# A change to a kernel

A Trainium2 kernel in raw Bass. Each change is traced through the code before it is run; then its result is given, and at the end why.

## The inputs

From the reference program:

~~~python
kernel_name = 'mk_xattn_ffn_d4_seqx_r4_09db22'
~~~

The reference program's inputs, by name, type and shape:

~~~text
x: float32 [4, 512, 256]
ctx_1024: float32 [4, 64, 256]
L0_xattn_Wq: float32 [256, 256]
L0_xattn_bq: float32 [256]
L0_xattn_Wkv: float32 [256, 512]
L0_xattn_bkv: float32 [512]
L0_xattn_Wo: float32 [256, 256]
L0_xattn_bo: float32 [256]
L0_ffn_router_w: float32 [256, 8]
L0_ffn_gate_proj: float32 [8, 256, 704]
L0_ffn_up_proj: float32 [8, 256, 704]
L0_ffn_down_proj: float32 [8, 704, 256]
L1_xattn_fm_w: float32 [16, 16]
L1_xattn_fm_b: float32 [16]
L1_xattn_fc_w: float32 [256, 512]
L1_xattn_fc_b: float32 [256]
L1_ffn_w_ln1: float32 [256]
L1_ffn_w_ln2: float32 [256]
L1_ffn_W_kvd: float32 [256, 64]
L1_ffn_W_qd: float32 [256, 64]
L1_ffn_W_ku: float32 [64, 128]
L1_ffn_W_qu: float32 [64, 128]
L1_ffn_W_vu: float32 [64, 256]
L1_ffn_W_ropeq: float32 [64, 128]
L1_ffn_W_ropek: float32 [256, 128]
L1_ffn_W_o: float32 [256, 256]
L1_ffn_Wg_s: float32 [256, 256]
L1_ffn_Wu_s: float32 [256, 256]
L1_ffn_Wd_s: float32 [256, 256]
L1_ffn_Wg_r: float32 [7, 256, 256]
L1_ffn_Wu_r: float32 [7, 256, 256]
L1_ffn_Wd_r: float32 [7, 256, 256]
L1_ffn_W_router: float32 [256, 7]
L1_ffn_routing_bias: float32 [7]
L2_ffn_w_gate: float32 [704, 256]
L2_ffn_w_up: float32 [704, 256]
L2_ffn_w_down: float32 [256, 704]
L3_xattn_w_q: float32 [256, 256]
L3_xattn_b_q: float32 [256]
L3_xattn_w_k: float32 [256, 256]
L3_xattn_b_k: float32 [256]
L3_xattn_w_v: float32 [256, 256]
L3_xattn_b_v: float32 [256]
L3_xattn_w_o: float32 [256, 256]
L3_xattn_b_o: float32 [256]
L3_ffn_Wg: float32 [256, 8]
L3_ffn_W1: float32 [8, 256, 512]
L3_ffn_W2: float32 [8, 256, 512]
L3_ffn_W3: float32 [8, 512, 256]
~~~

## The kernel

This version passes the check below. Parts that the changes do not touch are left out, as marked.

~~~python
from contextlib import ExitStack
import numpy as np
import concourse.bass as bass
from concourse import mybir
ALU = mybir.AluOpType
ACT = mybir.ActivationFunctionType
F32 = mybir.dt.float32
BF16 = mybir.dt.bfloat16
I32 = mybir.dt.int32
U32 = mybir.dt.uint32
AX_X = mybir.AxisListType.X
P = 128
B, S, D = 4, 512, 256
T = B * S // P
# ... lines 15 to 17 left out
H, HD = 16, 16
# ... lines 19 to 22 left out
NE = 8
TOP = 2
LN_EPS, RMS_EPS, L2_EPS = 1e-5, 1e-5, 1e-12
ROUTED = (TOP * B * S + NE * (P - 1)) // P
# ... lines 27 to 30 left out
def _constants():
    p = np.arange(P)
    parts = {
# ... lines 34 to 40 left out
        "pick": (p[:, None] % (2 * KC) == np.arange(2 * KC)[None, :]) & (p[:, None] % (2 * HD) < 3 * 2 * KC),
        "sumto": (np.arange(2 * HD)[None, None, :] % 8 == 2 * np.arange(4)[None, :, None] + p[:, None, None] // L).reshape(P, -1),
        "spread": ((p[:, None, None] % 32) == 2 * np.arange(4)[None, :, None] + np.arange(2 * HD)[None, None, :] // HD).reshape(P, -1),
        "iota8": np.tile(np.arange(NE), (P, 1)),
        "full": np.tile(np.arange(T) * P, (P, 1)),
        "iotab": np.tile(np.arange(ROUTED), (P, 1)),
        "tri8": np.tile((np.arange(NE)[None, :] < np.arange(NE)[:, None]).ravel(), (P, 1)),
# ... lines 48 to 53 stand in the diff
    inv = np.float32(1.0) / np.float32(10000.0) ** (np.arange(0, HH, 2, dtype=np.float32) / np.float32(HH))
    freqs = np.arange(S, dtype=np.float32)[None, :] * inv[r % (HH // 2)][:, None].astype(np.float32)
    parts["cos"] = np.cos(freqs)
    parts["sin"] = np.sin(freqs)
# ... lines 58 to 61 left out
    return np.concatenate([np.asarray(v, np.float32) for v in parts.values()], axis=1)
def positive(n):
    return not isinstance(n, int) or n > 0
def within(n, count):
    return n if isinstance(n, int) else n.with_bounds(min_val=0, max_val=count - 1)
class Semaphores:
# ... lines 68 to 74 left out
    def __call__(self, name):
        self.made.append(self.nc.alloc_semaphore(f"{self.tag}_{name}"))
        return self.made[-1]
def bcast(ap, axis, n):
    ap = ap.unsqueeze(axis)
    shape = list(ap.shape)
    shape[axis] = n
    return ap.broadcast_to(shape)
# ... lines 83 to 86 left out
def build(nc, ctx, ins, out):
    def sb(name, shape, dt=F32):
        return ctx.enter_context(nc.sbuf_tensor(name, shape, dt))
    consts = sb("consts", [P, ins["consts"].shape[1]])
    def const(k):
        return consts[:, CONST[k][0]:CONST[k][1]]
# ... lines 93 to 100 left out
    st6 = sb("stats", [P, T, 6])
    eps = sb("eps", [P, 1])
    ident_h = sb("ident_h", [P, P], BF16)
    causal_h = sb("causal_h", [P, P], BF16)
# ... lines 105 to 110 stand in the diff
    rows_in = [pool_sem(f"rows_in{j}") for j in range(2)]
    rows_got = [pool_sem(f"rows_got{r}") for r in range(RING)]
    rows_out = [pool_sem(f"rows_out{j}") for j in range(2)]
# ... lines 114 to 122 left out
    def rows(name, n_in, n_out):
# ... lines 124 to 173 left out
    with ExitStack() as st:
        sem = Semaphores(nc, st, "p")
        loaded, made, tr_done, tr_copied, prep = (sem(n) for n in (
# ... lines 177 to 180 left out
        with nc.Block() as block:
            FIRST = 7
            @block.sync
            def _(sp):
                sp.dma_start(consts[:], ins["consts"]).then_inc(loaded, 16)
                sp.dma_start(x[:], ins["x"].rearrange("b (t p) d -> p (b t) d", p=P)).then_inc(loaded, 16)
                sp.dma_start(ctx_load[:], ins["ctx_1024"].rearrange("b l d -> (b l) d")
                             .rearrange("(k p) d -> p k d", p=P)).then_inc(loaded, 16)
                sp.dma_start(ctx_tok[:], ins["ctx_1024"].rearrange("b l d -> l b d")).then_inc(loaded, 16)
                sp.dma_start(w.fmb_row[:], ins["L1_xattn_fm_b"].partition_broadcast(P)).then_inc(loaded, 16)
                sp.dma_start(fm_rows[:], ins["L1_xattn_fm_wT"]).then_inc(loaded, 16)
                sp.dma_start(w.fmb[:], ins["L1_xattn_fm_b8"]).then_inc(loaded, 16)
                for dst, src in loads[0:first_loads]:
                    sp.dma_start(dst, src).then_inc(weights_loaded[0], 16)
            @block.vector
            def _(dve):
# ... lines 197 to 202 left out
                nc.vector.tensor_copy(before_h[:], const("before")).then_inc(prep, 1)
                nc.vector.tensor_copy(ones_h[:], ones).then_inc(prep, 1)
                dve.wait_ge(made, 1)
                for quarter in range(4):
                    rows = slice(quarter * 2 * HD, (quarter + 1) * 2 * HD)
# ... lines 208 to 218 left out
            def _(pe):
                pe.wait_ge(loaded, 16 * FIRST)
                for t in range(B * L // P):
                    for k in range(KC):
                        last = nc.tensor.transpose(tp[:, k, t * P:(t + 1) * P], ctx_load[:, t, k * P:(k + 1) * P], ident)
                last.then_inc(tr_done, 1)
    def stay_busy(to, count):
        columns = to.shape[-1] // P
        for _ in range(count):
            nc.tensor.matmul(to.rearrange("p (a c) -> p a c", c=P), ident_h[:], bcast(ones_h[:], 1, columns), start=True, stop=True)
    def normalise(tag, x, xn, rms_weight=None, router=None, stats=None, stats_of_xn=None, arriving=None, early=()):
        with ExitStack() as st:
            sem = Semaphores(nc, st, tag)
# ... lines 232 to 234 left out
            st6 = tmp("st6", [P, T, 6]) if stats is None else stats
# ... lines 236 to 239 left out
            if router is not None:
                lp, wr, E = router
# ... lines 242 to 247 left out
                    def _(sp):
                        if arriving is not None:
                            sp.wait_ge(*arriving)
                        for dst, source, loaded in early:
                            sp.dma_start(dst, source).then_inc(loaded, 16)
# ... lines 253 to 298 left out
                def _(act):
                    act.preload_act_table(ACT.Sqrt)
                    act.wait_ge(step, 8 if rms_weight is None else 9)
                    nc.scalar.activation(root[:], var[:], ACT.Sqrt).then_inc(rooted, 1)
                    for t in range(T if stats_of_xn is None else 0):
                        act.wait_ge(turned, t + 1)
                        nc.scalar.copy(xnT[:, :, t * P:(t + 1) * P], tp[t % 4][:]).then_inc(copied, 1)
# ... lines 306 to 336 left out
    def normalise_twice(tag, x, inner, xn, weight, stats):
        with ExitStack() as st:
            sem = Semaphores(nc, st, tag)
# ... lines 340 to 388 left out
                def _(act):
                    def first(t):
                        nc.scalar.activation(inner[:, t, :], x[:, t, :], ACT.Identity, bias=shift[:, t:t + 1], scale=rstd[:, t:t + 1])\
                            .then_inc(made_act, 1)
                    act.preload_act_table(ACT.Sqrt)
                    act.wait_ge(step, 7)
                    nc.scalar.activation(root[:], var[:], ACT.Sqrt, bias=eps[:, 0:1]).then_inc(rooted, 1)
                    nc.scalar.activation(root_v[:], var[:], ACT.Sqrt).then_inc(rooted, 1)
                    act.wait_ge(shifted, 1)
                    first(by_act[0])
                    first(by_act[1])
                    for t in range(T):
                        act.wait_ge(turned, t + 1)
                        nc.scalar.copy(xnT[:, :, t * P:(t + 1) * P], tp[t % 4][:]).then_inc(copied, 1)
                        if t % 3 == 1 and t // 3 + 2 < len(by_act):
                            first(by_act[t // 3 + 2])
                @block.tensor
                def _(pe):
                    stay_busy(idle[:], 16)
                    for t in range(T):
                        if t >= 4:
                            pe.wait_ge(copied, t - 3)
                        pe.wait_ge(xn_ready, t + 1)
                        for k in range(KC):
                            last = nc.tensor.transpose(tp[t % 4][:, k, :], xn[:, t, k * P:(k + 1) * P], ident)
                        last.then_inc(turned, 1)
                        stay_busy(idle[:, 0:2 * P], 1)
    def feature_attention(tag, layer, wt, slot, NB, fp4, wo, bo):
# ... lines 417 to 420 left out
        QC = KC * SG
        AHEAD = 3
        LEAD = TB + 2
        GROUPS = [(0, 2), (2, 4)] + [(b * TB, (b + 1) * TB) for b in range(1, B)]
# ... lines 425 to 427 left out
        with ExitStack() as st:
            sem = Semaphores(nc, st, tag)
            tmp = lambda n, s, dt=F32: st.enter_context(nc.sbuf_tensor(f"{tag}_{n}", s, dt))
            ps = lambda n, s: st.enter_context(nc.psum_tensor(f"{tag}_{n}", s, F32))
            got = inner
# ... lines 433 to 449 left out
            qb, yb = ps("qb", [P, QC, P]), ps("yb", [P, D])
            used, counted, aggregated, rooted, inverted, shifted, xn_ready, turned, copied = (sem(n) for n in (
# ... lines 452 to 458 left out
            with nc.Block() as block:
# ... lines 460 to 481 left out
                def _(pe):
# ... lines 483 to 495 left out
                    def scores(t):
# ... lines 497 to 501 left out
                        for g in range(QC):
                            for half in range(2):
                                rows = slice(half * P // 2, (half + 1) * P // 2)
# ... lines 505 to 518 left out
                    def values(t):
# ... lines 520 to 524 left out
                        for c in range(OC):
                            if c % 2 == 0:
                                pe.wait_ge(pt_half, t * 2 + c // 2 + 1)
                            for i in range(4):
                                r, a = c * 2 + i // 2, i % 2
                                pair = r % 4 * 2 + r // 4
# ... lines 531 to 575 left out
                def _(act):
                    def roots(g):
                        lo, hi = GROUPS[g]
# ... lines 579 to 764 left out
    def cross_attention_turned(tag, wq, wk, wv, wo, bq, bk, bv, bo, loads=(), arriving=None, counted_already=False):
        ROWS = 4
        R = P // ROWS
# ... lines 768 to 773 left out
        with ExitStack() as st:
# ... lines 775 to 785 left out
            yb = ps("yb", [P, UT, D])
# ... lines 787 to 824 left out
                def _(act):
                    act.preload_act_table(ACT.Sqrt)
                    act.wait_ge(aggregated, T)
                    nc.scalar.activation(root[:], moments[:, :, 1], ACT.Sqrt, bias=eps[:, 0:1]).then_inc(rooted, 1)
                    for t in range(T):
                        act.wait_ge(turned, t + 1)
                        nc.scalar.copy(xnT[:, :, t * P:(t + 1) * P], tp[t % 3][:, 0, :].rearrange("p (k c) -> p k c", k=KC))\
                            .then_inc(copied, 1)
                @block.gpsimd
                def _(pool):
                    nc.gpsimd.memset(nm_parts[:], 0.0)
                    nc.gpsimd.tensor_copy(pick[:].rearrange("p g (a l) -> p (g a) l", l=L), bcast(const("pick"), 2, L))
# ... lines 837 to 880 left out
            with nc.Block() as block:
                if loads:
                    @block.sync
                    def _(sp):
                        for dst, src in loads:
                            sp.dma_start(dst, src).then_inc(weights_loaded[1], 16)
                        sp.wait_ge(weights_loaded[1], 16 * len(loads))
# ... lines 888 to 985 left out
                def _(pool):
                    part = lambda n: nm_parts[:].rearrange("p t (r c) -> p t r c", r=ROWS)[:, :, :, n * 2 * KC:(n + 1) * 2 * KC]
                    for u in range(UNITS):
                        pool.wait_ge(max_done, (u + 1) * ROWS)
                        if u >= 1:
                            pool.wait_ge(nm_turned, u)
                        nc.gpsimd.tensor_copy(part(0), nm[:]).then_inc(nm_step, 1)
                        pool.wait_ge(nm_step, u * 3 + 1)
                        nc.gpsimd.tensor_tensor(nm_left[:], nm[:], part(0), ALU.subtract).then_inc(nm_step, 1)
                        pool.wait_ge(nm_step, u * 3 + 2)
                        nc.gpsimd.tensor_copy(part(1), nm_left[:]).then_inc(nm_step, 1)
                        pool.wait_ge(nm_step, u * 3 + 3)
                        nc.gpsimd.tensor_tensor(part(2), nm_left[:], part(1), ALU.subtract).then_inc(nm_split, 1)
# ... lines 999 to 1035 left out
                def _(dve):
# ... lines 1037 to 1053 left out
                    def bias(u):
                        tiles = slice(u * UT, (u + 1) * UT)
# ... lines 1056 to 1082 left out
    def latent_attention(tag, x):
        PARTS = 3
# ... lines 1085 to 1090 left out
        with ExitStack() as st:
            sem = Semaphores(nc, st, tag)
# ... lines 1093 to 1095 left out
            parts = nc.dram_tensor(f"{tag}_parts", [2, B, PARTS * HD, H, S], BF16, kind="Internal").ap()
            stack_in = [sem(f"stack_in{j}") for j in range(SLOTS_HELD)]
            STACKED = 16 * 2 * len(RUNS)
            def load_stacks(sp, g):
                batch, first, slot = g // (H // SIDE), g % (H // SIDE) * SIDE, g % SLOTS_HELD
# ... lines 1101 to 1111 left out
                def _(dve):
                    half = HH * H // 2
                    for dst, src in ((qr[:], w.ropeq[:]), *((kr[:, k, :], w.ropek[:, k, :]) for k in range(KC))):
                        nc.vector.tensor_scalar(dst[:, 0:half], src[:, half:], -1.0, None, ALU.mult)
                        nc.vector.tensor_copy(dst[:, half:], src[:, 0:half])
            with ExitStack() as s2:
                sem2 = Semaphores(nc, s2, f"{tag}p")
                ps2 = lambda n, s: s2.enter_context(nc.psum_tensor(f"{tag}p_{n}", s, F32))
# ... lines 1120 to 1126 left out
                stored = [[sem2(f"stored_{n}{j}") for j in range(2)] for n in "kq"]
                lp = [ps2(f"lp{n}", [P, S]) for n in range(2)]
# ... lines 1129 to 1134 left out
                with nc.Block() as block:
# ... lines 1136 to 1173 left out
                    def _(act):
                        with act.Fori(0, B) as b:
                            for n in range(2):
                                act.wait_ge(lat_made, b * 2 + n + 1)
                                nc.scalar.copy(lat[n][:], lp[n][0:LAT, :]).then_inc(lat_done, 1)
                            act.wait_ge(v_made, b + 1)
                            nc.scalar.copy(va[:, bass.ts(b, TB), :, :].rearrange("p t h d -> p t (h d)"), vp[:])\
                                .then_inc(v_done, 1)
# ... lines 1182 to 1223 left out
                    def _(pool):
                        with pool.Fori(0, B) as b:
                            for n, (both, done) in enumerate(((sin_k, k_done), (sin_q, q_done))):
                                pool.wait_ge(both, b + 2)
                                pool.wait_ge(split_done[n], b * 2 + 1)
                                nc.gpsimd.tensor_tensor(whole[n], t1[n], t2[n], ALU.add).then_inc(done, 1)
                    @block.sync
                    def _(sp):
# ... lines 1232 to 1234 left out
                        rows = parts.rearrange("n b (t k d) h s -> n b k (d h) t s", t=PARTS, k=2)
# ... lines 1236 to 1258 left out
            with ExitStack() as s2:
                sem2 = Semaphores(nc, s2, f"{tag}a")
                ps2 = lambda n, s: s2.enter_context(nc.psum_tensor(f"{tag}a_{n}", s, F32))
                tmp2 = lambda n, s: s2.enter_context(nc.sbuf_tensor(f"{tag}a_{n}", s, F32))
                half = lambda n, s: s2.enter_context(nc.sbuf_tensor(f"{tag}a_{n}", s, BF16))
# ... lines 1264 to 1284 left out
                sums_rows, rc_rows = (nc.dram_tensor(f"{tag}_{n}", [2, SIDE, S], F32, kind="Internal").ap() for n in ("sums", "rc"))
# ... lines 1286 to 1292 left out
                with nc.Block() as block:
# ... lines 1294 to 1399 left out
                    def _(pool):
                        def lay_values(g):
# ... lines 1402 to 1405 left out
                            tiles = slice(o // KC * TB, (o // KC + 1) * TB)
# ... lines 1407 to 1517 left out
    def experts(tag, layer, x, wr, w_gate, w_up, w_down, F, rms_weight=None, shared=None, bias=None, outer=None,
                beside=None, result=None, follow=None):
        E = NE - 1 if shared else NE
        NB = ROUTED
        into = x if outer is None else outer
        assert NB % 2 == 1
        with ExitStack() as st:
            tmp = lambda n, s, dt=F32: st.enter_context(nc.sbuf_tensor(f"{tag}_{n}", s, dt))
            wt = [tmp(f"wt{k}", [P, T]) for k in range(TOP)]
# ... lines 1527 to 1532 stand in the diff
                NB = (TOP * B * S + E * (P - 1)) // P
                with ExitStack() as s2:
                    kept = s2.enter_context(nc.semaphore(f"{tag}_kept"))
                    kept_gu = s2.enter_context(nc.sbuf_tensor(f"{tag}_kgu", [P, E, KC, 2 * F], F32))
                    kept_d = x[:].rearrange("p t d -> p (t d)")[:, 0:E * F // P * D].rearrange("p (e f d) -> p e f d", e=E, d=D)
                    fills = [[(kept_gu[:, e, :, at:at + F], m[e].rearrange("(k p) f -> p k f", p=P))
                              for e in range(E) for at, m in ((0, w_gate), (F, w_up))],
                             [(kept_d[:, e], w_down[e].rearrange("(f p) d -> p f d", p=P)) for e in range(E)]]
                    with ExitStack() as s3:
                        beside_route = SharedExpert(s3, f"{tag}s", *shared, F, into, fills, kept)
                        with ExitStack() as s4:
                            lp = s4.enter_context(nc.psum_tensor(f"{tag}_lp", [P, T, NE], F32))
                            normalise(f"{tag}n", x, xn, rms_weight, (lp, wr, E), st6, early=beside_route.weights)
                            route(tag, lp, E, wt, slot, owner, token, bias, x, outer, beside_route)
                    kept_blocks(tag, kept_gu, kept_d, (kept, 16 * len(fills[0] + fills[1])), F, NB, E, owner, token)
            else:
# ... lines 1549 to 1594 stand in the diff
            FC = self.FC
            sem = Semaphores(nc, st, tag)
            tmp = lambda n, s: st.enter_context(nc.sbuf_tensor(f"{tag}_{n}", s, F32))
            self.wg, self.wu, self.wd = tmp("wg", [P, KC, F]), tmp("wu", [P, KC, F]), tmp("wd", [P, FC, D])
            room = xn[:].rearrange("p t d -> p (t d)").rearrange("p (j f s) -> p j f s", f=FC, s=S)
            self.sg, self.hT = room[:, 0], [room[:, 1], room[:, 2]]
            self.loaded, self.gate_made, self.up_made, self.sg_done, self.h_done, self.y_made, self.added = (sem(n) for n in (
# ... lines 1602 to 1604 left out
        def banks(self, st):
            ps = lambda n, s: st.enter_context(nc.psum_tensor(f"{self.tag}_{n}", s, F32))
# ... lines 1607 to 1613 left out
        def gate(self, pe, b):
            if b == 0:
                pe.wait_ge(self.loaded, 16 * 3)
# ... lines 1617 to 1648 left out
            last.then_inc(self.h_done, 1)
        def add(self, dve, b):
            for g in range(2):
# ... lines 1652 to 1658 stand in the diff
            tmp = lambda n, s, dt=F32: st.enter_context(nc.sbuf_tensor(f"{tag}r_{n}", s, dt))
            ps = lambda n, s: st.enter_context(nc.psum_tensor(f"{tag}r_{n}", s, F32))
            lg, lb = tmp("lg", [P, T, NE]), tmp("lb", [P, T, NE])
            m8, i8, i8f = tmp("m8", [P, T, 8]), tmp("i8", [P, T, 8], U32), tmp("i8f", [P, T, 8])
# ... lines 1663 to 1671 left out
            count = small[:, T * NE:(T + 1) * NE]
            found = small[:, (T + 1) * NE:(T + 1) * NE + 2 * ROUTED].rearrange("p (n b) -> p n b", n=2)
            place_i, place, at_i, at = ([tmp(f"{n}{k}", [P, T], dt) for k in range(TOP)] for n, dt in (
                ("place_i", U32), ("place", F32), ("at_i", U32), ("at", F32)))
            place_hot = [tmp(f"place_hot{k}", [P, T, P], BF16) for k in range(TOP)]
# ... lines 1677 to 1682 stand in the diff
                beside.banks(st)
                summed = sem("summed")
            sent, hot, token_made = sem("sent"), sem("hot"), sem("token")
            lg_done, prob_done, max_done, idx_done, step, ranked, counted, weighed = (sem(n) for n in (
                "lgd", "prob", "max", "idx", "step", "rank", "count", "wt"))
            with nc.Block() as block:
# ... lines 1689 to 1724 left out
                def _(sp):
                    sp.dma_start(x_rows.rearrange("(t p) d -> p t d", p=P), xn[:]).then_inc(sent, 16)
                    if rows is not None:
                        rows.load(sp)
                    if beside is not None:
                        for dst, source in beside.fills[0]:
                            sp.dma_start(dst, source).then_inc(beside.kept, 16)
                        sp.wait_ge(summed, 1)
                        for dst, source in beside.fills[1]:
                            sp.dma_start(dst, source).then_inc(beside.kept, 16)
                    sp.wait_ge(sent, 16)
                @block.gpsimd
                def _(pool):
                    if rows is not None:
                        rows.clear(pool)
                    if outer is not None:
                        last = nc.gpsimd.tensor_tensor(outer[:], outer[:], x[:], ALU.add)
                        if beside is not None:
# ... lines 1743 to 1749 stand in the diff
                    if bias is not None:
                        act.wait_ge(lg_done, 2)
                        nc.scalar.activation(lg[:, :, 0:E], lb[:, :, 0:E], ACT.Sigmoid).then_inc(prob_done, 1)
                        if beside is not None:
                            act.preload_act_table(ACT.Silu)
                            act.wait_ge(sent, 16)
                            for b in range(B):
                                beside.silu(act, b)
                    else:
                        act.wait_ge(weighed, 1)
                        for k in range(TOP):
                            nc.scalar.activation(wt[k][:], diff[:], ACT.Sigmoid, scale=(1.0, -1.0)[k]).then_inc(weighed, 1)
                @block.vector
                def _(dve):
                    if E < NE:
                        nc.vector.memset(lg[:], NEG).then_inc(lg_done, 1)
                    if bias is not None:
                        nc.vector.tensor_tensor(lb[:, :, 0:E], lp[:, :, 0:E], bcast(bias[:], 1, T), ALU.add).then_inc(lg_done, 1)
                        dve.wait_ge(prob_done, 1)
                    else:
                        nc.vector.tensor_copy(lg[:], lp[:]).then_inc(lg_done, 1)
# ... lines 1771 to 1779 left out
                    for k in range(TOP):
                        nc.vector.tensor_tensor(oh[k][:], bcast(i8f[:, :, k], 2, NE), bcast(const("iota8"), 1, T),
                                                ALU.is_equal).then_inc(step, 1)
# ... lines 1783 to 1814 left out
                    nc.vector.tensor_tensor(past[:, 0:NB, 0:E - 1], bcast(const("iotab")[:, 0:NB], 2, E - 1),
                                            bcast(first[:, 1:E], 1, NB), ALU.is_ge).then_inc(step, 1)
# ... lines 1817 to 1820 left out
                    nc.vector.tensor_reduce(own[:, 0:NB], past[:, 0:NB, 0:E - 1], AX_X, ALU.add).then_inc(step, 1)
                    dve.wait_ge(step, 16)
                    for k in range(TOP):
                        nc.vector.tensor_copy(slot[k][:], sf[k][:]).then_inc(step, 1)
                    dve.wait_ge(step, 17)
                    nc.vector.tensor_copy(owner[:, 0:NB], own[:, 0:NB]).then_inc(step, 1)
                    dve.wait_ge(step, 19)
                    for k in range(TOP):
                        nc.vector.tensor_scalar(place_i[k][:], slot[k][:], P - 1, None, ALU.bitwise_and).then_inc(step, 1)
# ... lines 1830 to 1833 left out
                    for k in range(TOP):
                        nc.vector.tensor_copy(place[k][:], place_i[k][:]).then_inc(step, 1)
# ... lines 1836 to 1839 left out
                    for k in range(TOP):
                        nc.vector.tensor_tensor(at_hot[k][:], bcast(at[k][:], 2, ROUTED), bcast(const("iotab"), 1, T),
                                                ALU.is_equal).then_inc(step, 1)
# ... lines 1843 to 1845 left out
                    for k in range(TOP):
                        nc.vector.tensor_tensor(place_hot[k][:], bcast(place[k][:], 2, P), bcast(const("iota128"), 1, T),
                                                ALU.is_equal).then_inc(hot, 1)
                    dve.wait_ge(step, 30)
                    for k in range(TOP):
                        nc.vector.tensor_scalar(numbers[k][:, :, 1, :], at_hot[k][:], const("place"), None, ALU.mult)\
# ... lines 1852 to 1855 left out
                    dve.wait_ge(token_made, 1)
                    nc.vector.tensor_copy(token_p[:], found[:, 1, :]).then_inc(step, 1)
                    dve.wait_ge(step, 31)
# ... lines 1859 to 1870 stand in the diff
        FULL = F // P
        LEFT = F % P
        PIECES = [(slice(0, P), slice(0, FULL))] + ([(slice(0, F % P), slice(FULL, FC))] if F % P else [])
        with ExitStack() as st:
            sem = Semaphores(nc, st, f"{tag}b")
            tmp = lambda n, s: st.enter_context(nc.sbuf_tensor(f"{tag}b_{n}", s, F32))
            ps = lambda n, s: st.enter_context(nc.psum_tensor(f"{tag}b_{n}", s, F32))
# ... lines 1878 to 1881 left out
            xT, hT, yb = ([tmp(f"{n}{j}", m) for j in range(2)] for n, m in (
                ("xT", [P, KC, P]), ("hT", [P, FC, P]), ("yb", [P, D])))
            gp, up = ps("gp", [P, -(-FC // 4) * 4, P]), ps("up", [P, -(-FC // 4) * 4, P])
            xp, yp = ps("xp", [P, KC, P]), ps("yp", [P, D])
# ... lines 1886 to 1893 stand in the diff
                sem(n) for n in ("xt", "xc", "gate", "up", "sg", "h", "ymade", "yc"))
            DN = 16 if F % P == 0 else 32
            with nc.Block() as block:
                @block.sync
                def _(sp):
# ... lines 1899 to 1903 left out
                    def load_down(e, j):
                        sp.dma_start(wd[j][:, 0:FULL, :],
                                     w_down[e, 0:FULL * P, :].rearrange("(f p) d -> p f d", p=P)).then_inc(d_in[j], 16)
                        if F % P:
                            sp.dma_start(wd[j][0:F % P, FULL, :], w_down[e, FULL * P:F, :]).then_inc(d_in[j], 16)
                    def step(n, j, gate_up=True):
                        if gate_up:
                            e = expert(n + 2)
                            sp.wait_ge(up_made, n + 2)
                            load_gate_up(e, j)
# ... lines 1914 to 1924 stand in the diff
                    load_gate_up(e, 0)
                    load_down(e, 0)
                    load_gate_up(expert(1), 1)
                    step(0, 0)
                    with sp.Fori(0, (NB - 3) // 2) as i:
# ... lines 1930 to 1939 stand in the diff
                        nc.gpsimd.tensor_copy(index[j][:], token[:, bass.ds(n, 1)]).then_inc(index_ready, 1)
                    def fetch(j):
                        pool.indirect_dma_start(xb[j][:], None, x_rows, bass.IndirectOffsetOnAxis(ap=index[j][:], axis=0))\
                            .then_inc(rows_in[j], 16)
                    def step(n, j):
                        pool.wait_ge(x_turned, n + 3)
                        pick(n + 3, 1 - j)
# ... lines 1947 to 1952 stand in the diff
                        pick(n, n % 2)
                        pool.wait_ge(index_ready, n + 1)
                        fetch(n % 2)
                    with pool.Fori(0, (NB - 5) // 2) as i:
# ... lines 1957 to 1962 stand in the diff
                        pe.wait_ge(rows_in[j], 16 * before[j] + 16 * count)
                        for k in range(KC):
                            last = nc.tensor.transpose(xp[:, k, :], xb[j][:, k * P:(k + 1) * P], ident)
# ... lines 1966 to 1972 left out
                    def gate(n, j, count):
                        pe.wait_ge(x_copied, n + 1)
                        pe.wait_ge(gu_in[j], 32 * count)
# ... lines 1976 to 1982 left out
                    def down(n, j, count):
                        pe.wait_ge(d_in[j], DN * count)
                        pe.wait_ge(y_copied, n + 1)
# ... lines 1986 to 2008 left out
                def _(act):
                    def silu(n):
                        act.wait_ge(gate_made, n + 1)
                        if positive(n):
                            act.wait_ge(h_done, n)
                        for rows, chunks in PIECES:
                            last = nc.scalar.activation(sg[rows, chunks, :], gp[rows, chunks, :], ACT.Silu)
                        last.then_inc(sg_done, 1)
                    act.preload_act_table(ACT.Silu)
                    silu(0)
                    with act.Fori(1, NB) as n:
                        silu(n)
                @block.vector
                def _(dve):
# ... lines 2023 to 2025 left out
                    def hidden(n, j):
                        dve.wait_ge(sg_done, n + 1)
                        dve.wait_ge(up_made, n + 2)
                        for rows, chunks in PIECES:
                            from_up = up[rows, chunks, :] if chunks.start == 0 else gp[P - LEFT:P, chunks, :]
                            last = nc.vector.tensor_tensor(hT[j][rows, chunks, :], from_up, sg[rows, chunks, :], ALU.mult)
                        last.then_inc(h_done, 1)
# ... lines 2033 to 2039 stand in the diff
                    hidden(0, 0)
                    def body(i, last_block=False):
                        for j in (1, 0):
# ... lines 2043 to 2054 left out
    def kept_blocks(tag, wgu, wd, kept, F, NB, experts_n, owner, token):
        FC = F // P
        with ExitStack() as st:
            sem = Semaphores(nc, st, f"{tag}b")
            tmp = lambda n, s: st.enter_context(nc.sbuf_tensor(f"{tag}b_{n}", s, F32))
            ps = lambda n, s: st.enter_context(nc.psum_tensor(f"{tag}b_{n}", s, F32))
            xb, xT, h, hT, yb = ([tmp(f"{n}{j}", m) for j in range(2)] for n, m in (
# ... lines 2062 to 2066 left out
            spare = tmp("spare", [P, 1])
            before = list(blocks_before)
            blocks_before[0] += (NB + 1) // 2
            blocks_before[1] += NB // 2
            index_ready, x_turned, x_copied, gu_made, sg_done, h_done, h_turned, h_copied, y_made, y_copied = (
                sem(n) for n in ("index", "xt", "xc", "gu", "sg", "h", "ht", "hc", "ymade", "yc"))
            with nc.Block() as block:
                @block.sync
                def _(sp):
                    for n in range(NB):
                        sp.wait_ge(y_copied, n + 1)
                        sp.dma_start(y_slots.rearrange("(n p) d -> n p d", p=P)[n], yb[n % 2][:]).then_inc(rows_out[n % 2], 16)
                    sp.wait_ge(rows_out[0], 16 * (before[0] + (NB + 1) // 2))
                    sp.wait_ge(rows_out[1], 16 * (before[1] + NB // 2))
                @block.gpsimd
                def _(pool):
                    for n in range(NB):
                        if n >= 2:
                            pool.wait_ge(x_turned, n - 1)
                        nc.gpsimd.tensor_copy(index[n % 2][:], token[:, n:n + 1]).then_inc(index_ready, 1)
                        pool.wait_ge(index_ready, n + 1)
                        nc.gpsimd.tensor_tensor(spare[:], const("place"), const("place"), ALU.add)
                        pool.indirect_dma_start(xb[n % 2][:], None, x_rows, bass.IndirectOffsetOnAxis(ap=index[n % 2][:], axis=0))\
                            .then_inc(rows_in[n % 2], 16)
# ... lines 2091 to 2144 left out
                def _(act):
                    def copy_hidden(n):
                        act.wait_ge(h_turned, n + 1)
                        if n >= 2:
                            act.wait_ge(y_made, n - 1)
                        nc.scalar.copy(hT[n % 2][:], hp[:, 0:FC, :]).then_inc(h_copied, 1)
                    act.preload_act_table(ACT.Silu)
                    for n in range(NB):
                        act.wait_ge(gu_made, n + 1)
                        if n >= 2:
                            act.wait_ge(h_done, n - 1)
                        nc.scalar.activation(sg[n % 2][:], gu[n % 2][:, 0:F], ACT.Silu).then_inc(sg_done, 1)
                        if n >= 1:
                            copy_hidden(n - 1)
                    copy_hidden(NB - 1)
# ... lines 2160 to 2194 left out
        for dst, src, n, (am, sc, rc, a, mg), result, before in jobs:
# ... lines 2196 to 2199 left out
        for am, sc, rc, a, mg, src, dst, result, before in parts:
            nc.vector.tensor_reduce(am, src, AX_X, ALU.max, apply_absolute_value=True).then_inc(done, 1)
        for j, (am, sc, rc, a, mg, src, dst, result, before) in enumerate(parts):
            after(j, 1)
            nc.vector.tensor_scalar(rc, am, SIXTH_UP, 1e-12, ALU.mult, ALU.max).then_inc(done, 1)
        for am, sc, rc, a, mg, src, dst, result, before in parts:
# ... lines 2206 to 2208 left out
        for j, (am, sc, rc, a, mg, src, dst, result, before) in enumerate(parts):
            after(j, 2)
            nc.vector.reciprocal(rc, rc).then_inc(done, 1)
        for j, (am, sc, rc, a, mg, src, dst, result, before) in enumerate(parts):
            after(j, 4)
            nc.vector.tensor_tensor(v3(a), src, bcast(rc, 2, FP4_BLOCK), ALU.mult).then_inc(done, 1)
        for j, (am, sc, rc, a, mg, src, dst, result, before) in enumerate(parts):
            after(j, 5)
            nc.vector.tensor_scalar(mg.bitcast(U32), a.bitcast(U32), EXPONENT, None, ALU.bitwise_and).then_inc(done, 1)
        for j, (am, sc, rc, a, mg, src, dst, result, before) in enumerate(parts):
            after(j, 6)
            nc.vector.tensor_scalar(mg, mg, 1.0, HALVES_OF_ONE, ALU.max, ALU.mult).then_inc(done, 1)
        for j, (am, sc, rc, a, mg, src, dst, result, before) in enumerate(parts):
            after(j, 7)
            nc.vector.tensor_tensor(a, a, mg, ALU.add).then_inc(done, 1)
        for j, (am, sc, rc, a, mg, src, dst, result, before) in enumerate(parts):
            after(j, 8)
            nc.vector.tensor_tensor(a, a, mg, ALU.subtract).then_inc(done, 1)
        for j, (am, sc, rc, a, mg, src, dst, result, before) in enumerate(parts):
# ... lines 2228 to 2231 left out
        dst, src, n, (am, sc, rc, a, mg), result, before = job
# ... lines 2233 to 2239 left out
    class Fp4Weights:
# ... lines 2241 to 2245 left out
        def begin(self, st):
            tag = self.tag
            sem = Semaphores(nc, st, tag)
# ... lines 2249 to 2307 left out
    def lookup_and_feed_forward(tag, layer, wt, slot, NB, F, weights):
# ... lines 2309 to 2311 left out
        with ExitStack() as st:
            sem = Semaphores(nc, st, tag)
            tmp = lambda n, s, dt=F32: st.enter_context(nc.sbuf_tensor(f"{tag}_{n}", s, dt))
            ps = lambda n, s: st.enter_context(nc.psum_tensor(f"{tag}_{n}", s, F32))
            got = inner
# ... lines 2317 to 2344 left out
            tiles = lambda b: range(b * TB, (b + 1) * TB)
# ... lines 2346 to 2356 left out
            with nc.Block() as block:
                @block.gpsimd
                def _(pool):
# ... lines 2360 to 2365 left out
                    def rows(n, steps, count):
# ... lines 2367 to 2753 left out
~~~

## The check

Each version is built for the chip and then run in the instruction-level simulator with its race detector on. The run must end, and the outputs must be finite and agree with the reference within bounds. A version can fail by a data race, a semaphore race, a deadlock, NaN or inf, wrong values, a read of memory that it has not written, or a refusal by the build. The simulator fills memory that was never written with NaN and refuses most reads of bytes that still belong to an earlier tile. The race detector takes semaphore waits and drains, with what follows from them, as order. Queue order serves between TensorE's matmuls and transposes, except in the row-tile case below; on another engine it does not order a compute instruction's write after an earlier compute instruction's read, whatever the distance. It also counts as data races, when nothing orders them, two engines on one PSUM bank and 32-partition quadrant, reads included; two matmuls from different row tiles of one tiling mode into one bank and quadrant; and two Pool instructions in which different Q7 cores both read or both write the same 16 partitions, the cores being counted from each operand's start partition. A wait on an engine's compute instruction covers its earlier compute instructions. Most reads of SBUF or PSUM bytes last written under another tensor's name are refused, padding included.

## Change 1, to the kernel above

~~~diff
--- before.py
+++ after.py
@@ -48,6 +48,8 @@
         "iota128": np.tile(np.arange(P), (P, 1)),
         "tiles": np.tile(np.arange(T), (P, 1)),
         "place": p[:, None],
+        "pair0": np.tile(np.arange(T) + 1, (P, 1)),
+        "pair1": np.tile(np.arange(T) + T + 1, (P, 1)),
         "iota64": np.tile(np.arange(L), (P, 1)),
     }
     r = p // H
@@ -105,6 +107,7 @@
     before_h, ones_h = sb("before_h", [P, P], BF16), sb("ones_h", [P, P], BF16)
     x_rows = nc.dram_tensor("x_rows", [B * S, D], F32, kind="Internal").ap()
     y_slots = nc.dram_tensor("y_slots", [SLOTS, D], F32, kind="Internal").ap()
+    y_pairs = nc.dram_tensor("y_pairs", [(TOP * T + 1) * P, D], F32, kind="Internal").ap()
     RING = 16
     pool_sem = lambda n: ctx.enter_context(nc.semaphore(n))
     weights_loaded = [ctx.enter_context(nc.semaphore(f"weights_loaded{n}")) for n in range(2)]
@@ -1527,6 +1530,7 @@
             slot = [tmp(f"slot{k}", [P, T], U32) for k in range(TOP)]
             owner = tmp("owner", [P, ROUTED], I32)
             token = tmp("token", [P, ROUTED], U32)
+            pair = None if result is None else tmp("pair", [P, ROUTED], U32)
             if beside is not None:
                 beside.begin(st)
             if shared:
@@ -1549,46 +1553,41 @@
                 with ExitStack() as s2:
                     lp = s2.enter_context(nc.psum_tensor(f"{tag}_lp", [P, T, NE], F32))
                     normalise(f"{tag}n", x, xn, rms_weight, (lp, wr, E), st6)
-                    route(tag, lp, E, wt, slot, owner, token, bias, x, outer, rows=beside)
-                blocks(tag, w_gate, w_up, w_down, F, NB, E, owner, token, beside)
+                    route(tag, lp, E, wt, slot, owner, token, bias, x, outer, rows=beside, pair=pair)
+                blocks(tag, w_gate, w_up, w_down, F, NB, E, owner, token, beside, pair)
             if follow is not None:
                 follow(wt, slot, NB)
                 return
             with ExitStack() as s2:
                 sem = Semaphores(nc, s2, tag)
-                got = s2.enter_context(nc.sbuf_tensor(f"{tag}_got", [P, RING, D], F32))
+                got = [s2.enter_context(nc.sbuf_tensor(f"{tag}_got{k}", [P, T, D], F32)) for k in range(TOP)]
                 used, stored = sem("used"), sem("stored")
+                PARTS = ((0, 2), (2, 6), (6, 10), (10, 13), (13, 15), (15, 16))
+                loaded = [sem(f"loaded{g}") for g in range(len(PARTS))]
                 with nc.Block() as block:
-                    @block.gpsimd
-                    def _(pool):
-                        for n in range(T * TOP):
-                            if n >= RING:
-                                pool.wait_ge(used, n - RING + 1)
-                            pool.indirect_dma_start(got[:, n % RING, :], None, y_slots[0:NB * P, :], bass.IndirectOffsetOnAxis(
-                                ap=slot[n % TOP][:, n // TOP:n // TOP + 1], axis=0)).then_inc(rows_got[n % RING], 16)
                     @block.sync
                     def _(sp):
-                        if result is not None:
-                            tiles = result.rearrange("b (t p) d -> p (b t) d", p=P)
-                            STORES = ((0, 4), (4, 8), (8, 12), (12, 14), (14, 15), (15, 16))
-                            for lo, hi in STORES:
-                                sp.wait_ge(used, hi * TOP)
-                                sp.dma_start(tiles[:, lo:hi, :], into[:, lo:hi, :]).then_inc(stored, 16)
-                            sp.wait_ge(stored, 16 * len(STORES))
+                        for g, (lo, hi) in enumerate(PARTS):
+                            for k in range(TOP):
+                                rows = y_pairs[(1 + k * T + lo) * P:(1 + k * T + hi) * P, :]
+                                sp.dma_start(got[k][:, lo:hi, :], rows.rearrange("(t p) d -> p t d", p=P)).then_inc(loaded[g], 16)
+                    @block.scalar
+                    def _(act):
+                        tiles = result.rearrange("b (t p) d -> p (b t) d", p=P)
+                        for lo, hi in PARTS:
+                            act.wait_ge(used, hi * TOP)
+                            act.dma_start(tiles[:, lo:hi, :], into[:, lo:hi, :]).then_inc(stored, 16)
+                        act.wait_ge(stored, 16 * len(PARTS))
                     @block.vector
                     def _(dve):
-                        for n in range(T * TOP):
-                            t, k = n // TOP, n % TOP
-                            dve.wait_ge(rows_got[n % RING], 16 * (layer * T * TOP // RING + n // RING + 1))
-                            if n:
-                                dve.wait_ge(used, n)
-                            nc.vector.scalar_tensor_tensor(into[:, t, :], got[:, n % RING, :], wt[k][:, t:t + 1], into[:, t, :],
-                                                           ALU.mult, ALU.add).then_inc(used, 1)
-                            if k == TOP - 1 and t and result is None:
-                                nc.vector.bn_stats(st6[:, t - 1, :], into[:, t - 1, :])
-                        if result is None:
-                            dve.wait_ge(used, T * TOP)
-                            nc.vector.bn_stats(st6[:, T - 1, :], into[:, T - 1, :])
+                        for g, (lo, hi) in enumerate(PARTS):
+                            dve.wait_ge(loaded[g], 16 * TOP)
+                            for n in range(lo * TOP, hi * TOP):
+                                t, k = n // TOP, n % TOP
+                                if n:
+                                    dve.wait_ge(used, n)
+                                nc.vector.scalar_tensor_tensor(into[:, t, :], got[k][:, t, :], wt[k][:, t:t + 1], into[:, t, :],
+                                                               ALU.mult, ALU.add).then_inc(used, 1)
     class SharedExpert:
         def __init__(self, st, tag, w_gate, w_up, w_down, F, into, fills, kept):
             self.FC, self.into, self.fills, self.kept, self.tag = F // P, into, fills, kept, tag
@@ -1652,7 +1651,7 @@
                 dve.wait_ge(self.y_made, b * 2 + g + 1)
                 tiles = slice(b * TB + g * 2, b * TB + g * 2 + 2)
                 nc.vector.tensor_tensor(self.into[:, tiles, :], self.yp[g][:], self.into[:, tiles, :], ALU.add).then_inc(self.added, 1)
-    def route(tag, lp, E, wt, slot, owner, token, bias, x, outer, beside=None, rows=None):
+    def route(tag, lp, E, wt, slot, owner, token, bias, x, outer, beside=None, rows=None, pair=None):
         NB = ROUTED
         with ExitStack() as st:
             sem = Semaphores(nc, st, f"{tag}r")
@@ -1677,6 +1676,8 @@
             at_hot = [tmp(f"at_hot{k}", [P, T, ROUTED]) for k in range(TOP)]
             numbers = [tmp(f"numbers{k}", [P, T, 2, ROUTED], BF16) for k in range(TOP)]
             token_p, token_f = tmp("token_p", [P, ROUTED]), tmp("token_f", [P, ROUTED])
+            if pair is not None:
+                after_spare, row_i = tmp("after_spare", [P, ROUTED]), tmp("row_i", [P, ROUTED], U32)
             if beside is None:
                 idle = ps("idle", [P, S])
             else:
@@ -1743,7 +1744,7 @@
                             last.then_inc(summed, 1)
                     pool.wait_ge(step, 30)
                     for k in range(TOP):
-                        nc.gpsimd.tensor_tensor(numbers[k][:, :, 0, :], at_hot[k][:], bcast(const("tiles"), 2, ROUTED), ALU.mult)\
+                        nc.gpsimd.tensor_tensor(numbers[k][:, :, 0, :], at_hot[k][:], bcast(const("tiles" if pair is None else f"pair{k}"), 2, ROUTED), ALU.mult)\
                             .then_inc(hot, 1)
                 @block.scalar
                 def _(act):
@@ -1859,12 +1860,20 @@
                     nc.vector.scalar_tensor_tensor(token_f[:], found[:, 0, :], float(P), token_p[:], ALU.mult, ALU.add)\
                         .then_inc(step, 1)
                     dve.wait_ge(step, 32)
-                    nc.vector.tensor_copy(token[:], token_f[:])
+                    if pair is None:
+                        nc.vector.tensor_copy(token[:], token_f[:])
+                    else:
+                        nc.vector.tensor_scalar(after_spare[:], token_f[:], float((T - 1) * P), None, ALU.add).then_inc(step, 1)
+                        nc.vector.tensor_copy(pair[:], token_f[:])
+                        dve.wait_ge(step, 33)
+                        nc.vector.tensor_copy(row_i[:], after_spare[:]).then_inc(step, 1)
+                        dve.wait_ge(step, 34)
+                        nc.vector.tensor_scalar(token[:], row_i[:], T * P - 1, None, ALU.bitwise_and)
                     if beside is not None:
                         beside.hidden(dve, 3)
                         for b in (2, 3):
                             beside.add(dve, b)
-    def blocks(tag, w_gate, w_up, w_down, F, NB, experts_n, owner, token, rounds=None):
+    def blocks(tag, w_gate, w_up, w_down, F, NB, experts_n, owner, token, rounds=None, pair=None):
         assert F % P in (0, P // 2)
         FC = -(-F // P)
         FW = [min(P, F - f * P) for f in range(FC)]
@@ -1886,8 +1895,16 @@
             index = [st.enter_context(nc.sbuf_tensor(f"{tag}b_index{j}", [P, 1], U32)) for j in range(2)]
             spare = tmp("spare", [P, 1])
             index_ready = sem("index")
+            if pair is not None:
+                row = [st.enter_context(nc.sbuf_tensor(f"{tag}b_row{j}", [P, 1], U32)) for j in range(2)]
+                row_ready = sem("row")
+                stored, stored_before = [sem(f"stored{j}") for j in range(2)], [0, 0]
+            else:
+                stored = rows_out
             gu_in, d_in = ([sem(f"{n}{j}") for j in range(2)] for n in ("guin", "din"))
             before = list(blocks_before)
+            if pair is None:
+                stored_before = before
             blocks_before[0] += (NB + 1) // 2
             blocks_before[1] += NB // 2
             x_turned, x_copied, gate_made, up_made, sg_done, h_done, y_made, y_copied = (
@@ -1914,11 +1931,11 @@
                         e = expert(n + 1)
                         sp.wait_ge(y_made, n + 1)
                         load_down(e, 1 - j)
-                        if positive(n):
+                        if pair is None and positive(n):
                             store(n - 1, 1 - j)
                     def store(n, j):
                         sp.wait_ge(y_copied, n + 2)
-                        sp.dma_start(y_slots.rearrange("(n p) d -> n p d", p=P)[n], yb[j][:]).then_inc(rows_out[j], 16)
+                        sp.dma_start(y_slots.rearrange("(n p) d -> n p d", p=P)[n], yb[j][:]).then_inc(stored[j], 16)
                     for used in (x_turned, up_made, y_made, y_copied):
                         sp.sem_inc(used, 1)
                     e = expert(0)
@@ -1930,10 +1947,10 @@
                         for j in (1, 0):
                             step(i * 2 + 2 - j, j)
                     step(NB - 2, 1, gate_up=False)
-                    for n in (NB - 2, NB - 1):
+                    for n in (NB - 2, NB - 1) if pair is None else ():
                         store(n, n % 2)
-                    sp.wait_ge(rows_out[0], 16 * (before[0] + NB // 2 + 1))
-                    sp.wait_ge(rows_out[1], 16 * (before[1] + NB // 2))
+                    sp.wait_ge(stored[0], 16 * (stored_before[0] + NB // 2 + 1))
+                    sp.wait_ge(stored[1], 16 * (stored_before[1] + NB // 2))
                 @block.gpsimd
                 def _(pool):
                     def pick(n, j):
@@ -1947,6 +1964,15 @@
                         pool.wait_ge(index_ready, n + 4)
                         nc.gpsimd.tensor_tensor(spare[:], const("place"), const("place"), ALU.add)
                         fetch(1 - j)
+                        if pair is not None:
+                            send(n - 1, 1 - j)
+                    def send(n, j):
+                        pool.wait_ge(y_copied, n + 2)
+                        nc.gpsimd.tensor_copy(row[j][:], pair[:, bass.ds(n, 1)]).then_inc(row_ready, 1)
+                        pool.wait_ge(row_ready, n + 1)
+                        nc.gpsimd.tensor_tensor(spare[:], const("place"), const("place"), ALU.add)
+                        pool.indirect_dma_start(y_pairs, bass.IndirectOffsetOnAxis(ap=row[j][:], axis=0), yb[j][:], None)\
+                            .then_inc(stored[j], 16)
                     for n in range(4):
                         if n >= 2:
                             pool.wait_ge(x_turned, n)
@@ -1957,6 +1983,8 @@
                         for j in (1, 0):
                             step(i * 2 + 2 - j, j)
                     step(NB - 4, 1)
+                    for n in range(NB - 4, NB) if pair is not None else ():
+                        send(n, n % 2)
                 @block.tensor
                 def _(pe):
                     def turn_rows(n, j, count):
@@ -2033,7 +2061,7 @@
                     def copy_out(n, j, count):
                         dve.wait_ge(y_made, n + 2)
                         if positive(count):
-                            dve.wait_ge(rows_out[j], 16 * before[j] + 16 * count)
+                            dve.wait_ge(stored[j], 16 * stored_before[j] + 16 * count)
                         nc.vector.tensor_copy(yb[j][:], yp[:]).then_inc(y_copied, 1)
                     copy_rows(0, 0)
                     copy_rows(1, 1)
~~~

### Trace

1. The hunks in order.
- `_constants`: adds columns `pair0` (t+1) and `pair1` (t+17).
- `build`: DRAM `y_pairs`, 33·128 = 4224 rows of D.
- `experts`: SBUF `pair` [P, ROUTED] U32 when `result` is set, passed to `route` and `blocks`.
- Final block of `experts`: `got` becomes two [P, 16, 256] tiles, filled by SP from `y_pairs` on `loaded[g]`; stores move to ACT; the Pool gather and the `bn_stats` lines go.
- `route`: parameter `pair`; tiles `after_spare`, `row_i`; Pool multiplies by `pair{k}`; DVE forms `pair` and `token`, `step` 33 and 34.
- `blocks`: tiles `row[j]`, semaphores `row_ready`, `stored[j]`; SP's stores drop; Pool gains `send`; `copy_out` waits on `stored`.

2. Constants. `CONST` is built in lines left out; whether it takes the new names cannot be read. Values reach 32, exact in the BF16 `numbers`.

3. Index arithmetic. ROUTED = (4096 + 8·127)//128 = 39. The matmul that fills `found` is left out. An occupied slot gives `token_f` = 128·(k·16+t+1)+p. For k=0, t=0, p=5: `pair` = 133, `after_spare` = 133+1920 = 2053, and with 2047 gives 5. For k=1, t=15, p=127: `pair` = 4223, the last row; 6143 & 2047 = 2047. The reader takes rows `(1 + k * T + lo) * P` on, the same mapping. Each (k, t, p) owns one slot, so rows 128 to 4223 are each written once.

4. Empty slots. No one-hot term contributes, so `found[:, 0, :]` and `found[:, 1, :]` are 0 and `pair` = 0; `token` = 1920, a valid row of `x_rows`. There are 39·128 − 4096 = 896 empty slots, and all scatter to row 0 of `y_pairs`. The Trainium skill, DMA: Bandwidth & Descriptors, states that a repeated destination index within one scatter leaves one writer's data. Row 0 is never read, so values are unharmed; the order across DMAs is step 7.

5. DVE tail of `route`. `token_f` is covered by `step` ≥ 32, `after_spare` by 33, `row_i` by 34. The copy into `pair` has no increment; it is read only in the next block, as `token` is. U32 in and out for the `bitwise_and`. Nothing open here.

6. Counts in `blocks`, NB = 39. Pool's loop runs i = 0..16, n = i·2+1 (j=1) and i·2+2 (j=0), so n = 1..34, then `step(35, 1)`. Sends are `send(n - 1, 1 - j)`: blocks 0..34, buffer = block % 2 (n=1 sends 0 from `yb[0]`; n=35 sends 34 from `yb[0]`). The tail sends 35..38. That is 20 even and 19 odd; SP waits for 16·(19+1) = 320 and 16·19 = 304, which agree. `y_copied` is raised by 1 first, so `y_copied` ≥ n+2 means `copy_out(n)` is done, the same wait the old `store` used. `row_ready` counts one per send, n+1 matches. `rows_in` still uses `before`. `rows_out` is no longer raised in this call, so a later call without `pair` would hang; `result` marks the last layer, and the callers are left out.

7. Are two sends ordered on row 0? `send(n)` waits on `y_copied` ≥ n+2. `copy_out(n)` waits on `stored[j]` ≥ 16·count, which with count = n//2 covers `send(n-2)` complete. So same-parity sends are ordered. For `send(n-1)`, on the other semaphore, Pool's waits between the two sends are `x_turned`, `index_ready`, `y_copied`, `row_ready`; `y_copied` ≥ n+2 reaches back only to `stored` for n−2 and, through `copy_out(n-1)`, n−3. Nothing waits for `send(n-1)` to finish. The same page states that two DMAs on one queue are not ordered in their writes without the completion wait. Rows 128 and up are disjoint between blocks. Row 0 is written by both when two adjacent blocks each hold empty slots. The 4096 pairs fill at most 32 full blocks plus one partial per expert; with 8 experts the used blocks number between 32 and 39, each expert's last block is partial unless its count is a multiple of 128. The final expert's last block is partial and any unused block after it is wholly empty. If the used count is below 39, the last used block and the next, or two unused ones, are adjacent and both write row 0. All 39 used needs padding of 896 over 8 experts, a mean of 112, against about 64 typical, giving roughly 36 used blocks. So blocks 36, 37, 38 are likely empty, and sends 37 and 38 both write row 0 unordered: a write-write race in DRAM, subject to the drawn routing.

8. `row[j]` reuse. The copy in `send(n)` overwrites the index read by `send(n-2)`; step 7 shows that DMA complete by then. `yb[j]` is likewise held by `stored[j]`.

9. Pool neighbours. `send` adds a second write of `spare`. In `step`, the first `spare` write is followed by `fetch`, then the `row` copy, then `row_ready` ≥ n+1, which covers earlier Pool instructions. The second `spare` write is followed by the next `pick` and its `index_ready` wait, or by the next `send`'s `row_ready` wait. All operands start at partition 0, so each core keeps its own 16 partitions.

10. Deadlock? `step(n)` issues fetch n+3, then blocks on `copy_out(n-1)`, which needs `send(n-3)`, issued earlier. PE needs rows up to n+3 at most for this to hold; if PE turns block m+2 or m+3 before finishing block m, fetch n+3 covers block n−1's needs up to n+2. The PE loop is left out; the printed waits form no cycle.

11. Final block. `loaded[g]` gets two DMAs and the wait is for the full 32. `used` chains each DVE instruction; ACT waits `hi * TOP` = 4, 12, 20, 26, 30, 32, then `stored` = 96. ACT may issue plain DMAs. The sends finish before the block ends through SP's waits. `got` grows from 16 to 32 KiB a partition; the total cannot be formed. `result.rearrange` assumes every call without `follow` has a `result`; the callers are left out.

12. Weighing. Counts, indices and values agree. The one open fault is step 7: adjacent scatters on different semaphores both write row 0 of `y_pairs`, near certain with the trailing empty blocks. The printed lines give no order between them, so the forecast is a data race in DRAM; the result values would be right were it not reported.

Verdict before the run: it fails with a data race (chance of passing: 40 in 100).

### Result

The version failed with a data race.

~~~text
RaceCondition: Single-core race (core 0)
WRITE(y_pairs) without proper synchronization with prior op WRITE(y_pairs) that updates e3b_stored1 to 288, but this WRITE only waited on e3b_stored1 >= 272 since its last clear or decrement (32 increments before that are not counted). Both are SDMA packets (numbered per (queue, engine) ring, over the whole run, in the order their producers registered them): prior is packets on SWDGE queue 0 (qPoolDynamic) engines 0,1,2,3,4,5,6,7,8,9,10,11,12,13,14,15 (#215 on engine 0); current is packets on SWDGE queue 0 (qPoolDynamic) engines 0,1,2,3,4,5,6,7,8,9,10,11,12,13,14,15 (#216 on engine 0): the two [cut]
Prior Instruction I-17421 :  PL DMACopy out=[dt.float32@y_pairs_set:[[256, 4224], [1, 256]]] in=[dt.float32@e3b_yb1_set:[[256, 128], [1, 256]], dt.uint32@e3b_row1_set:[[1, 128], [1, 1]], R[Pool_last_index_17419]] queue=qPoolDynamic mode=Copy oob_is_err=True cce_op=AluOpType.bypass single_packet=False ant_dge_precooked=False  update:S[e3b_stored1]+=16
Current Instruction I-17428 :  PL DMACopy out=[dt.float32@y_pairs_set:[[256, 4224], [1, 256]]] in=[dt.float32@e3b_yb0_set:[[256, 128], [1, 256]], dt.uint32@e3b_row0_set:[[1, 128], [1, 1]], R[Pool_last_index_17426]] queue=qPoolDynamic mode=Copy oob_is_err=True cce_op=AluOpType.bypass single_packet=False ant_dge_precooked=False  update:S[e3b_stored0]+=16
~~~

## Trying a fix

Step 7 found it: the prior write is `send(35)`, raising `e3b_stored1` to 16·18 = 288; the current one is `send(36)`, which inherits only `copy_out(35)`'s 16·17 = 272. The message is cut. Each `send` needs the other buffer's previous count, loop sends included.

~~~diff
--- before.py
+++ after.py
@@ -1969,4 +1969,5 @@
                     def send(n, j):
                         pool.wait_ge(y_copied, n + 2)
+                        pool.wait_ge(stored[1 - j], 8 * (n + j))
                         nc.gpsimd.tensor_copy(row[j][:], pair[:, bass.ds(n, 1)]).then_inc(row_ready, 1)
                         pool.wait_ge(row_ready, n + 1)
~~~

Before block n the other parity has sent (n+j)/2 blocks, so 8·(n+j) is their full count: 288 at n = 36, 304 at 38, 320 never needed. The next increment of that semaphore is `send(n+1)`, issued after the wait. Each awaited DMA is already issued, so no cycle appears. The loop's first wait is for 0, a small risk. Sends 37 and 38 and the final block have not yet run, yet their printed counts agree. Chance of passing: 85 in 100.

The patched version passed the check.

The run confirms that ordering adjacent `send`s suffices in the simulator; the patched version was not run on a chip. It cures the fault but gives up all overlap between scatters, also where blocks share no row. Empty slots still repeat row 0 within one scatter, which is never read; unique indices would mend that.

## Why change 1 failed

The Trainium skill, DMA: Bandwidth & Descriptors, gives the deciding rule: DMAs on one queue are not ordered in their writes; only the full completion count orders them. Before the change, each block's `store` wrote its own rows of `y_slots`, so no two shared a row. On a chip the values would likely survive, as the loads start at row 128.

The trace in hindsight. Step 7 decided it: adjacent sends on different semaphores, both writing row 0. It singled out sends 37 and 38; the reported pair is 35 and 36, likely its other case, the last used block and the next. It assumed count = n//2 from left-out lines, and the message's 272 for `copy_out(35)` agrees. Its 36 used blocks were a guess about routing; the reported pair fits it without proving it. Step 4's zero for empty slots rested on the left-out matmul, and the printed part of the message names `y_pairs` but no row. No second fault showed. The doubts on `CONST`, `rows_out`, deadlock, space and `result` (steps 2, 6, 10, 11) did not bear out: the patched version built, ended and passed.

To carry over. When per-block stores to fixed rows become double-buffered indirect scatters, work out the index that empty or padding slots receive. Check that two scatters that can be in flight together share no destination row, a discard row included, or that one is ordered after the other's full count, by its own wait or through other waits.
